# A change to a kernel

A Trainium2 kernel in raw Bass. Each change is traced through the code before it is run; then its result is given, and at the end why.

## The inputs

From the reference program:

~~~python
kernel_name = 'mk_dlrm_tower_d1_rec_r8_3f5d0b'
~~~

The reference program's inputs, by name, type and shape:

~~~text
dense_ctx: float32 [1024, 16]
ids: int32 [1024, 39]
tbl_0: float32 [1000, 16]
tbl_1: float32 [12500, 16]
tbl_2: float32 [1000, 16]
tbl_3: float32 [125000, 16]
tbl_4: float32 [12500, 16]
tbl_5: float32 [12500, 16]
tbl_6: float32 [125000, 16]
tbl_7: float32 [125000, 16]
tbl_8: float32 [12500, 16]
tbl_9: float32 [1000, 16]
tbl_10: float32 [12500, 16]
tbl_11: float32 [1250, 16]
tbl_12: float32 [12500, 16]
tbl_13: float32 [1000, 16]
tbl_14: float32 [1000, 16]
tbl_15: float32 [1000, 16]
tbl_16: float32 [125000, 16]
tbl_17: float32 [1000, 16]
tbl_18: float32 [125000, 16]
tbl_19: float32 [1000, 16]
tbl_20: float32 [1000, 16]
tbl_21: float32 [1250, 16]
tbl_22: float32 [125000, 16]
tbl_23: float32 [1000, 16]
tbl_24: float32 [1000, 16]
tbl_25: float32 [12500, 16]
tbl_26: float32 [12500, 16]
tbl_27: float32 [12500, 16]
tbl_28: float32 [1000, 16]
tbl_29: float32 [1250, 16]
tbl_30: float32 [125000, 16]
tbl_31: float32 [1000, 16]
tbl_32: float32 [12500, 16]
tbl_33: float32 [1000, 16]
tbl_34: float32 [1000, 16]
tbl_35: float32 [125000, 16]
tbl_36: float32 [1000, 16]
tbl_37: float32 [12500, 16]
tbl_38: float32 [1250, 16]
W_top1: float32 [400, 512]
b_top1: float32 [512]
W_top2: float32 [512, 256]
b_top2: float32 [256]
W_top3: float32 [256, 1]
L0_rec_w0: float32 [1521, 128]
L0_rec_w1: float32 [4992, 128]
L0_rec_w2: float32 [4992, 128]
L0_rec_b0: float32 [128]
L0_rec_b1: float32 [128]
L0_rec_b2: float32 [128]
~~~

## The kernel

This version passes the check below. Parts that the changes do not touch are left out, as marked.

~~~python
import numpy as np
import concourse.bass as bass
from concourse import mybir
from contextlib import ExitStack
B = 1024
M = 39
D = 16
O = 128
Q = 32
NQ = 4
R = 512
BT = R // D
NT = B // BT
NG = 9
NF = M - NQ * NG
C12 = NQ * NG + NF
C0 = NG + 1
TAIL = M - Q
HALF = TAIL // 2 + 1
XR = M + HALF - 1
BLK = 128
NB = B // BLK
TPB = BLK // BT
CTX = 16
F1, F2 = 512, 256
NH = B // R
S_FULL = NG
NS = S_FULL + NF
T_PART, T_B, T_A = range(3)
NT0 = 3
WIDE = 3
NZ = 4
NZH = 3
NZL = 2
NPJ = 2
MODES = {0: "VGGF", 1: "FFGVGGFVGGFVG", 2: "FFGVGGFVGGFVG"}
SPREADS = "sabcd"
class Chunk:
    def __init__(self, layer, c):
        self.layer, self.c, self.mode = layer, c, MODES[layer][c]
        if layer == 0:
            self.blocks = list(range(WIDE * c, min(WIDE * c + WIDE, C0)))
            self.spread = "s" if c < NG // WIDE else None
        elif c == 0:
            self.blocks = [NQ * NG + f for f in range(NF)]
            self.spread = None
        else:
            j, g = divmod(c - 1, NG // WIDE)
            self.blocks = [NQ * (g * WIDE + k) + j for k in range(WIDE)]
            self.slots = slice(g * WIDE, g * WIDE + WIDE)
            self.spread = SPREADS[1 + j]
        self.first, self.last = c == 0, c == len(MODES[layer]) - 1
def layer_chunks(layer):
    return [Chunk(layer, c) for c in range(len(MODES[layer]))]
class Part:
    def __init__(self, t):
        self.t = t
        static = isinstance(t, int)
        self.kind = "first" if static and t == 0 else "last" if static and t == NT else "middle"
        layers = {"first": [0, 1], "middle": [0, 2, 1], "last": [2]}[self.kind]
        self.chunks = [k for layer in layers for k in layer_chunks(layer)]
        self.before = [] if self.kind == "first" else layer_chunks(1)
    def count(self, what, r=0, at=None):
        t = self.t if at is None else at
        inside = self.before + self.chunks
        n = len(self.before)
        rel = sum(map(what, inside[n:n + r])) if r >= 0 else -sum(map(what, inside[n + r:n]))
        if self.kind == "first":
            return rel
        head = sum(map(what, layer_chunks(0) + layer_chunks(1)))
        every = head + sum(map(what, layer_chunks(2)))
        return t * every + (head - every + rel)
    def buffer(self, what, r, ring, like):
        return self.count(what, r, at=like) % ring
    def back(self, what, r, n):
        inside = self.before + self.chunks
        found = [k for k in range(len(self.before) + r) if what(inside[k])]
        if len(found) < n:
            assert self.kind == "first"
            return None
        return found[-n] - len(self.before)
    def get(self, r):
        inside = self.before + self.chunks
        k = r + len(self.before)
        return inside[k] if k >= 0 else None
def every(k):
    return 1
def split(k):
    return int(k.mode in "VG")
def by_vector(k):
    return int(k.mode == "V")
def by_pool(k):
    return int(k.mode == "G")
def starts_spread(k):
    return int(k.spread is not None and (k.c == (0 if k.layer == 0 else 1) or (k.layer and (k.c - 1) % (NG // WIDE) == 0)))
# ... lines 96 to 98 left out
SLOT_F, SLOT_S = {}, {}
# ... lines 100 to 104 left out
NWF, NWS = len(SLOT_F), len(SLOT_S)
NF0, NS0 = (sum(k[0] == 0 for k in s) for s in (SLOT_F, SLOT_S))
LAG = 2
TOP = F1 // 128 + F2 // 128 + 1
def cin_tower(nc, ids, tables, ctxT, w0a, w0b, wf, ws, cin_b, wt1, wt1c, bt1, wt2, bt2, wt3, out):
    fp32, fp32r, i32 = mybir.dt.float32, mybir.dt.float32r, mybir.dt.int32
    ALU, ACT, AX = mybir.AluOpType, mybir.ActivationFunctionType, mybir.AxisListType
    with ExitStack() as ctx:
        def sb(name, shape, dt=fp32):
            return ctx.enter_context(nc.sbuf_tensor(name, shape, dt))
        def sem(name):
            return ctx.enter_context(nc.semaphore(name))
        xt = nc.dram_tensor("xt_scratch", (NT, XR, R), fp32, kind="Internal").ap()
        idx = sb("idx", [BLK, M], i32)
        emb = sb("emb", [BLK, M * D])
        X = sb("X", [128, 2, NS, R])
        X0 = sb("X0", [128, NT0, R])
        Z = sb("Z", [128, NZ, WIDE, R])
        ZH = sb("ZH", [128, NZH, WIDE, R], fp32r)
        ZL = sb("ZL", [128, NZL, WIDE, R], fp32r)
        PA = sb("PA", [128, R])
        PB = sb("PB", [128, R])
        WF = sb("WF", [128, NWF, O])
        WH = sb("WH", [128, NWS, O], fp32r)
        WL = sb("WL", [128, NWS, O], fp32r)
        cb = sb("cb", [128, 3])
        ones = sb("ones", [128, 128])
        WT3 = sb("WT3", [128, F2 // 128])
        BT1 = sb("BT1", [128, F1 // 128])
        BT2 = sb("BT2", [128, F2 // 128])
        S = sb("S", [128, 3, B])
        ss = sb("ss", [128, 3, BT])
        sr = sb("sr", [128, 3, BT])
        root = sb("root", [128, 3, BT])
# ... lines 139 to 141 left out
        inv = sb("inv", [128, 3, BT])
# ... lines 143 to 145 left out
        WT1 = Xtop[:, cut[0]:cut[1]].rearrange("p (k n) -> p k n", k=3)
        WT1C = Xtop[0:CTX, cut[1]:cut[2]]
        WT2 = Xtop[:, cut[2]:cut[3]].rearrange("p (k n) -> p k n", n=F2)
        CT = Xtop[0:CTX, cut[3]:cut[4]]
        H1 = Xtop[:, cut[4]:cut[5]].rearrange("p (k n) -> p k n", n=R)
        Zall = Z[:].rearrange("p a b c -> p (a b c)")
        H2 = Zall[:, 0:F2 // 128 * R].rearrange("p (k n) -> p k n", n=R)
        Y = Zall[0:1, F2 // 128 * R:F2 // 128 * R + B]
        Xodd = X[:, 1, :, :].rearrange("p s r -> p (s r)")
        W0A, W0B = Xodd[:, 0:C0 * O], Xodd[:, C0 * O:2 * C0 * O]
        NWB = NWS - NS0
        half = NWB // 2 * O
        WSA, WSB = Zall[:, 0:half], Xodd[:, 2 * C0 * O:2 * C0 * O + NWB * O - half]
        def bank(name):
            return ctx.enter_context(nc.psum_tensor(name, [128, R], fp32))
        acc = [bank(f"acc{k}") for k in range(3)]
        sq = [bank(f"sq{k}") for k in range(3)]
        PJ = [bank(f"PJ{k}") for k in range(NPJ)]
        nrm = [sq[k][:, 0:BT] for k in range(3)]
        idx_in = sem("idx_in")
        gathered = sem("gathered")
        xt_written = sem("xt_written")
        steps_seen = sem("steps_seen")
        tiles_there = sem("tiles_there")
        x_loaded = [sem("x_loaded_even"), sem("x_loaded_odd")]
        x0_loaded = sem("x0_loaded")
        w0_in, ws_in, wf_in, wt_in = sem("w0_in"), sem("ws_in"), sem("wf_in"), sem("wt_in")
        w0_folded = sem("w0_folded")
        wh_ready = sem("wh_ready")
        w_ready = sem("w_ready")
        ones_ready = sem("ones_ready")
        spread_ready = sem("spread_ready")
        z_ready = sem("z_ready")
# ... lines 179 to 187 left out
        norm2 = [sem(f"norm2_{k}") for k in range(3)]
        rooted = [sem(f"rooted{k}") for k in range(3)]
        p0_ready = sem("p0_ready")
        s_ready = sem("s_ready")
        chain = sem("chain")
        top_ready = sem("top_ready")
        top_used = sem("top_used")
        y_out = sem("y_out")
        block = ctx.enter_context(nc.Block())
        def bc_d(a):
            return a.unsqueeze(2).to_broadcast([128, BT, D])
        def bd(a):
            return a.rearrange("p (b d) -> p b d", d=D)
        @block.gpsimd
        def _(pool):
            def fetch_indices(n):
                pool.dma_start(idx[:], ids[bass.ds(n * BLK, BLK), :]).then_inc(idx_in, 16)
                pool.wait_ge(idx_in, 16 * n + 16)
                pool.sem_inc(steps_seen, 1)
            def gather(fields):
                for f in fields:
                    nc.gpsimd.indirect_dma_start(
                        out=emb[:, f * D:(f + 1) * D], out_offset=None, in_=tables[f],
                        in_offset=bass.IndirectOffsetOnAxis(ap=idx[:, f:f + 1], axis=0),
                    ).then_inc(gathered, 16)
            def write_block(n):
                pool.wait_ge(gathered, 16 * M * n + 16 * M)
                pool.sem_inc(steps_seen, 1)
                for k in range(TPB):
                    at = (n * TPB + k) * (XR * R)
                    e = emb[k * BT:(k + 1) * BT, :].rearrange("b (m d) -> b m d", d=D)
                    pool.dma_start(bass.AP(xt.tensor, at, [[D, BT], [R, M], [1, D]]), e).then_inc(xt_written, 16)
                    pool.dma_start(bass.AP(xt.tensor, at + M * R, [[D, BT], [R, XR - M], [1, D]]),
                                   e[:, Q:Q + XR - M, :]).then_inc(xt_written, 16)
            def block_written(n):
                pool.wait_ge(xt_written, 32 * TPB * n + 32 * TPB)
                pool.sem_inc(tiles_there, TPB)
            def step(t, like, between=()):
                part = Part(t)
                between = dict(between)
                for r, k in enumerate(part.chunks):
                    if not by_pool(k):
                        continue
                    pool.wait_ge(zh_ready, part.count(split, r) + 1)
                    old = part.back(split, r, NZL)
                    if old is not None:
                        pool.wait_ge(used, part.count(every, old) + 1)
                    n = len(k.blocks)
                    z = Z[:, part.buffer(every, r, NZ, like), 0:n, :]
                    zh = ZHf[:, part.buffer(split, r, NZH, like), 0:n, :]
                    zl = ZL[:, part.buffer(split, r, NZL, like), 0:n, :]
                    nc.gpsimd.tensor_tensor(zl, z, zh, ALU.subtract).then_inc(zl_pool, 1)
                    work = between.pop(sum(map(by_pool, part.chunks[:r])), None)
                    if work:
                        work()
            fetch_indices(0)
            gather(range(M))
            write_block(0)
            block_written(0)
            step(0, 0)
            quarters = [range(M * k // 4, M * (k + 1) // 4) for k in range(4)]
            nper = sum(map(by_pool, Part(1).chunks))
            def lookups(n, k):
                fields = list(quarters[k])
                cuts = [fields[len(fields) * i // nper:len(fields) * (i + 1) // nper] for i in range(nper)]
                work = {i: (lambda g=g: gather(g)) for i, g in enumerate(cuts) if g}
                return work
            fetch_indices(1)
            gather(range(M))
            write_block(1)
            block_written(1)
            with pool.Fori(0, NB - 2) as i:
                fetch_indices(i + 2)
                for k in range(TPB):
                    step(TPB * i + 1 + k, 1 + k % 2, lookups(i + 2, k).items())
                write_block(i + 2)
                block_written(i + 2)
            done = TPB * (NB - 2)
            with pool.Fori(0, (NT - 2 - done) // 2) as i:
                step(2 * i + (done + 1), 1)
                step(2 * i + (done + 2), 2)
            step(NT - 1, 1)
            step(NT, 2)
        @block.sync
        def _(sp):
            def source(t, row, ap):
                return bass.AP(xt.tensor, t * (XR * R) + row * R, ap)
            def load_x(t, par):
                for q in range(NQ):
                    sp.dma_start(X[Q * q:Q * q + Q, par, 0:NG, :],
                                 source(t, q, [[0, Q], [NQ * R, NG], [1, R]])).then_inc(x_loaded[par], 16)
                sp.dma_start(X[:, par, S_FULL:NS, :],
                             source(t, NQ * NG, [[0, 128], [1, NF * R]])).then_inc(x_loaded[par], 16)
            def load_x0(t):
                for q in range(NQ):
                    slots = slice(T_PART, T_B + 1) if q < NF else slice(T_PART, T_PART + 1)
                    ap = [[R, Q], [0, 2], [1, R]] if q < NF else [[R, Q], [1, R]]
                    sp.dma_start(X0[Q * q:Q * q + Q, slots, :], source(t, 0, ap)).then_inc(x0_loaded, 16)
                rest = slice(Q * NF, Q * NF + HALF * TAIL)
                for dst, src in ((X0[0:Q * NF, T_A, :], source(t, NQ * NG, [[R, NF], [0, Q], [1, R]])),
                                 (X0[rest, T_A, :], source(t, Q, [[0, HALF], [R, TAIL], [1, R]])),
                                 (X0[rest, T_B, :], source(t, Q, [[R, HALF], [R, TAIL], [1, R]]))):
                    sp.dma_start(dst, src).then_inc(x0_loaded, 16)
            def step(t, par):
                part = Part(t)
                n0 = len(MODES[0])
                sp.wait_ge(tiles_there, t + 2)
                sp.wait_ge(z_ready, part.count(every, n0))
                load_x0(t + 1)
                sp.wait_ge(z_ready, part.count(every, n0 + len(MODES[2])))
                load_x(t + 1, 1 - par)
            sp.wait_ge(tiles_there, 1)
            sp.wait_ge(ones_ready, 1)
            load_x0(0)
            load_x(0, 0)
            sp.wait_ge(tiles_there, 2)
            sp.wait_ge(z_ready, len(MODES[0]))
            load_x0(1)
            sp.wait_ge(w_ready, 3)
            load_x(1, 1)
            with sp.Fori(0, (NT - 2) // 2) as i:
                step(2 * i + 1, 1)
                step(2 * i + 2, 0)
            last = Part(NT - 1)
            sp.wait_ge(z_ready, last.count(every, len(MODES[0]) + len(MODES[2])))
            for dst, src in ((WT1, wt1), (WT1C, wt1c), (WT2, wt2), (WT3[:], wt3), (BT1[:], bt1), (BT2[:], bt2),
                             (CT, ctxT)):
                sp.dma_start(dst, src).then_inc(wt_in, 16)
            sp.wait_ge(top_used, NH * TOP)
            sp.dma_start(out, Y).then_inc(y_out, 16)
            sp.wait_ge(y_out, 16)
        @block.scalar
        def _(act):
            def load(dst, src, s):
                act.dma_start(dst, src).then_inc(s, 16)
            load(W0A, w0a, w0_in)
            load(W0B, w0b, w0_in)
# ... lines 325 to 328 left out
            flat = WH[:].rearrange("p c o -> p (c o)")
            act.wait_ge(ws_in, 32)
            nc.scalar.copy(flat[:, NS0 * O:NS0 * O + half], WSA).then_inc(wh_ready, 1)
            nc.scalar.copy(flat[:, NS0 * O + half:NWS * O], WSB).then_inc(wh_ready, 1)
            act.wait_ge(w0_folded, 1)
            nc.scalar.copy(flat[:, 0:NS0 * O], W0A[:, 0:NS0 * O]).then_inc(wh_ready, 1)
            act.wait_ge(wf_in, 32)
            def upper(part, r, like):
                k = part.chunks[r]
                if not split(k):
                    return
                act.wait_ge(z_ready, part.count(every, r) + 1)
                old = part.back(split, r, NZH)
                if old is not None:
                    act.wait_ge(used, part.count(every, old) + 1)
                n = len(k.blocks)
                nc.scalar.copy(ZH[:, part.buffer(split, r, NZH, like), 0:n, :],
                               Z[:, part.buffer(every, r, NZ, like), 0:n, :]).then_inc(zh_ready, 1)
            def spread(part, r, like, src, quads=True):
                k = part.chunks[r]
                pj = PJ[part.buffer(starts_spread, r, NPJ, like)]
                old = part.back(starts_spread, r, NPJ)
                if old is not None:
                    act.wait_ge(z_ready, part.count(every, old) + NG // WIDE)
                if k.layer == 0:
                    nc.scalar.copy(pj[:], src).then_inc(spread_ready, NQ)
                    return
                j = SPREADS.index(k.spread) - 1
                for q in range(NQ):
                    nc.scalar.copy(pj[Q * q:Q * q + Q, :], src[Q * j:Q * j + Q, :]).then_inc(spread_ready, 1)
            def bias0(t):
                act.wait_ge(raw[0], t + 1)
                nc.scalar.activation(acc[0][:], acc[0][:], ACT.Identity, bias=cb[:, 0:1]).then_inc(biased[0], 1)
                act.wait_ge(biased[0], t + 1)
                nc.scalar.activation(sq[0][:], acc[0][:], ACT.Square).then_inc(squared[0], 1)
            def bias1(t):
                act.wait_ge(raw[1], t + 1)
                nc.scalar.activation(PB[:], acc[1][:], ACT.Identity, bias=cb[:, 1:2]).then_inc(biased[1], 1)
                act.wait_ge(biased[1], t + 1)
            def square1(t):
                nc.scalar.activation(sq[1][:], PB[:], ACT.Square).then_inc(squared[1], 1)
            def bias2(t):
                act.wait_ge(scaled2, t + 1)
                nc.scalar.activation(acc[2][:], acc[2][:], ACT.Identity, bias=cb[:, 2:3]).then_inc(biased[2], 1)
                act.wait_ge(biased[2], t + 1)
                nc.scalar.activation(sq[2][:], acc[2][:], ACT.Square).then_inc(squared[2], 1)
            def take_root(k, t):
                act.wait_ge(norm2[k], t + 1)
                nc.scalar.activation(root[:, k, :], nrm[k], ACT.Sqrt).then_inc(rooted[k], 1)
            def layer0_factor(t, like):
                act.wait_ge(x0_loaded, 16 * 7 * (t + 1))
                spread(Part(t), 0, like, X0[:, T_PART, :])
            def step(t, like, more=True):
                part = Part(t)
                n0, n2 = len(MODES[0]), len(MODES[2])
                def l2(c):
                    return n0 + c if part.kind == "middle" else c
                def l1(c):
                    return n0 + c if part.kind == "first" else n0 + n2 + c
                def spread1(j):
                    spread(part, l1(1 + j * 3), like, PA[:])
                def spread2(j):
                    spread(part, l2(1 + j * 3), like, PB[:])
# ... lines 392 to 397 left out
                else:
# ... lines 399 to 401 left out
                    for c in range(n2):
# ... lines 403 to 415 left out
                        if part.kind == "middle":
                            if c == 10:
                                act.wait_ge(p0_ready, t + 1)
                                spread1(0)
                            if c == 12:
                                spread1(1)
                if part.kind == "last":
                    bias2(t - 1)
                    take_root(2, t - 1)
                    return
                if part.kind == "first":
                    act.wait_ge(p0_ready, t + 1)
                    spread1(0)
                    spread1(1)
# ... lines 430 to 445 left out
                step(2 * i + 2, 2)
            step(NT - 1, 1, more=False)
            step(NT, 2)
            act.wait_ge(wt_in, 16 * 7)
            n = 0
            for h in range(NH):
                for H, bias, blocks in ((H1, BT1, F1 // 128), (H2, BT2, F2 // 128)):
                    for o in range(blocks):
                        n += 1
                        act.wait_ge(top_ready, n)
                        nc.scalar.activation(H[:, o, :], acc[n % 3][:], ACT.Relu,
                                             bias=bias[:, o:o + 1]).then_inc(top_used, 1)
                n += 1
                act.wait_ge(top_ready, n)
                nc.scalar.copy(Y[0:1, h * R:h * R + R], acc[n % 3][0:1, :]).then_inc(top_used, 1)
        @block.vector
        def _(dve):
            nc.vector.memset(X0[Q * NF:128, T_B:T_A + 1, :], 0.0).then_inc(chain, 1)
            dve.wait_ge(chain, 1)
            nc.vector.memset(ones[:], 1.0).then_inc(ones_ready, 1)
            dve.wait_ge(w0_in, 32)
            nc.vector.tensor_tensor(W0A[:, 0:NS0 * O], W0A[:, 0:NS0 * O], W0B[:, 0:NS0 * O],
                                    ALU.add).then_inc(w0_folded, 1)
# ... lines 469 to 473 left out
            for n, (a, b, src) in enumerate(cuts):
                dve.wait_ge(wh_ready, n + 1)
                nc.vector.tensor_tensor(lo[:, a:b], src, hi[:, a:b], ALU.subtract).then_inc(w_ready, 1)
            dve.wait_ge(w_ready, 3)
            def form(part, r, like, par):
                k = part.chunks[r]
                old = part.back(every, r, NZ)
                if old is not None:
                    if by_pool(part.get(old)):
                        dve.wait_ge(zl_pool, part.count(by_pool, old) + 1)
                    elif by_vector(part.get(old)):
                        dve.wait_ge(zl_vector, part.count(by_vector, old) + 1)
# ... lines 486 to 495 left out
                P = PA if k.layer == 1 else PB
# ... lines 497 to 505 left out
            def lower(part, r, like):
                k = part.get(r)
                if k is None or not by_vector(k):
                    return
                dve.wait_ge(zh_ready, part.count(split, r) + 1)
                old = part.back(split, r, NZL)
                if old is not None:
                    dve.wait_ge(used, part.count(every, old) + 1)
                n = len(k.blocks)
                nc.vector.tensor_tensor(ZL[:, part.buffer(split, r, NZL, like), 0:n, :],
# ... lines 516 to 518 left out
            LINK = 4
            def reduce(k, t, src):
                dve.wait_ge(squared[k], t + 1)
                nc.vector.reduce_sum(sr[:, k, :], bd(src), axis=AX.X)
                nc.vector.reduce_sum(ss[:, k, :], bd(sq[k][:]), axis=AX.X).then_inc(summed[k], 1)
            def invert(k, t, n):
                def link(ins, m):
                    ins.then_inc(chain, 1)
                    dve.wait_ge(chain, n + m)
                dve.wait_ge(rooted[k], t + 1)
                link(nc.vector.reciprocal(rr[:, k, :], root[:, k, :]), 1)
                link(nc.vector.scalar_tensor_tensor(ra[:, k, :], rr[:, k, :], -0.5, nrm[k], ALU.mult, ALU.mult), 2)
                link(nc.vector.tensor_tensor(rb[:, k, :], ra[:, k, :], rr[:, k, :], ALU.mult), 3)
                link(nc.vector.scalar_tensor_tensor(inv[:, k, :], rb[:, k, :], 1.5, rr[:, k, :], ALU.add, ALU.mult), 4)
            def keep_sums(k, t):
                return nc.vector.tensor_tensor(S[:, k, bass.ds(t * BT, BT)], sr[:, k, :], inv[:, k, :], ALU.mult)
            def norm0(t, n):
                invert(0, t, n)
                keep_sums(0, t)
                nc.vector.tensor_tensor(bd(PA[:]), bd(acc[0][:]), bc_d(inv[:, 0, :]), ALU.mult).then_inc(p0_ready, 1)
            def scale2(t):
                dve.wait_ge(raw[2], t + 1)
                nc.vector.tensor_tensor(bd(acc[2][:]), bd(acc[2][:]), bc_d(inv[:, 1, :]), ALU.mult).then_inc(scaled2, 1)
            def step(t, like, par=None, loads=None):
                part = Part(t)
                n0, n2, n1 = map(len, (MODES[0], MODES[2], MODES[1]))
                n = 1 + LINK + 3 * LINK * (t - 1)
                r = 0
                flushed = 0
                def advance(par):
                    nonlocal r
                    form(part, r, like, par)
                    if r - LAG >= flushed:
                        lower(part, r - LAG, like)
                    r += 1
                def flush():
                    nonlocal flushed
                    for c in range(r - LAG, r):
                        lower(part, c, like)
                    flushed = r
                if part.kind == "middle":
                    flushed = -LAG
                if part.kind != "last":
                    dve.wait_ge(x_loaded[par], loads * (16 * 5))
                    for c in range(n0):
                        advance(par)
                if part.kind == "first":
                    flush()
                    reduce(0, t, acc[0][:])
                    norm0(t, 1)
                else:
                    if part.kind == "last":
                        flush()
                    dve.wait_ge(biased[1], t)
                    for c in range(n2):
                        advance(1 if par is None else 1 - par)
                        if c == 4:
                            reduce(1, t - 1, PB[:])
                            if part.kind == "middle":
                                reduce(0, t, acc[0][:])
                        if c == 9:
                            invert(1, t - 1, n)
                            keep_sums(1, t - 1)
                            if part.kind == "middle":
                                norm0(t, n + LINK)
                if part.kind == "last":
                    flush()
                    scale2(t - 1)
                    reduce(2, t - 1, acc[2][:])
                    invert(2, t - 1, n + LINK)
                    keep_sums(2, t - 1).then_inc(s_ready, 1)
                    return
                dve.wait_ge(p0_ready, t + 1)
                for c in range(n1):
                    advance(par)
                    if part.kind == "middle":
                        if c == 4:
                            scale2(t - 1)
                        if c == 6:
                            reduce(2, t - 1, acc[2][:])
                        if c == 12:
                            invert(2, t - 1, n + 2 * LINK)
                            keep_sums(2, t - 1)
            step(0, 0, 0, 1)
            with dve.Fori(0, (NT - 2) // 2) as i:
                step(2 * i + 1, 1, 1, i + 1)
# ... lines 605 to 608 left out
        def _(pe):
            def products(part, r, like):
                k = part.chunks[r]
                a = acc[k.layer][:]
                n = len(k.blocks)
                def take(W, slot, z, first, last):
                    for j, b in enumerate(k.blocks):
                        ins = nc.tensor.matmul(a, W[:, slot[k.layer, b], :], z[:, j, :],
                                               start=first and j == 0, stop=last and j == n - 1)
                    return ins
                if not split(k):
                    pe.wait_ge(z_ready, part.count(every, r) + 1)
                    ins = take(WF, SLOT_F, Z[:, part.buffer(every, r, NZ, like)], k.first, k.last)
                else:
                    zh = ZH[:, part.buffer(split, r, NZH, like)]
                    pe.wait_ge(zh_ready, part.count(split, r) + 1)
                    take(WH, SLOT_S, zh, k.first, False)
                    take(WL, SLOT_S, zh, False, False)
# ... lines 627 to 630 left out
                    ins = take(WH, SLOT_S, ZL[:, part.buffer(split, r, NZL, like)], False, k.last)
                ins.then_inc(used, 1)
                if k.last:
                    pe.wait_ge(used, part.count(every, r) + 1)
                    pe.sem_inc(raw[k.layer], 1)
            def norm(k, t):
                pe.wait_ge(summed[k], t + 1)
                nc.tensor.matmul(nrm[k], ones[:], ss[:, k, :], start=True, stop=True).then_inc(norm2[k], 1)
            def step(t, like):
                part = Part(t)
                n0 = len(MODES[0])
                for r, k in enumerate(part.chunks):
                    if part.kind == "middle" and r == 0:
                        pe.wait_ge(p0_ready, t)
                    products(part, r, like)
                    if k.layer == 2 and k.c == 4:
                        norm(1, t - 1)
                        if part.kind == "middle":
                            norm(0, t)
                    if k.layer == 1 and k.c == 7 and part.kind == "middle":
                        norm(2, t - 1)
                    if part.kind == "first" and r == n0 - 1:
                        norm(0, t)
                if part.kind == "last":
                    norm(2, t - 1)
            pe.wait_ge(ones_ready, 1)
            pe.wait_ge(wf_in, 32)
            pe.wait_ge(w_ready, 3)
            step(0, 0)
            with pe.Fori(0, (NT - 2) // 2) as i:
                step(2 * i + 1, 1)
                step(2 * i + 2, 2)
            step(NT - 1, 1)
            step(NT, 2)
            pe.wait_ge(wt_in, 16 * 7)
            pe.wait_ge(s_ready, 1)
            n = 0
            def bank_of(n):
                if n > 3:
                    pe.wait_ge(top_used, n - 3)
                return acc[n % 3]
            for h in range(NH):
                cols = slice(h * R, h * R + R)
                for o in range(F1 // 128):
                    n += 1
                    a, u = bank_of(n), slice(o * 128, o * 128 + 128)
                    for k in range(3):
                        nc.tensor.matmul(a[:], WT1[:, k, u], S[:, k, cols], start=(k == 0), stop=False)
                    nc.tensor.matmul(a[:], WT1C[:, u], CT[:, cols], start=False, stop=True).then_inc(top_ready, 1)
                pe.wait_ge(top_used, n)
                for o in range(F2 // 128):
                    n += 1
                    a = bank_of(n)
                    for k in range(F1 // 128):
                        last = nc.tensor.matmul(a[:], WT2[:, k, o * 128:o * 128 + 128], H1[:, k, :],
                                                start=(k == 0), stop=(k == F1 // 128 - 1))
                    last.then_inc(top_ready, 1)
                pe.wait_ge(top_used, n)
                n += 1
                a = bank_of(n)
                for k in range(F2 // 128):
                    last = nc.tensor.matmul(a[0:1, :], WT3[:, k:k + 1], H2[:, k, :],
                                            start=(k == 0), stop=(k == F2 // 128 - 1))
                last.then_inc(top_ready, 1)
def layer0_rows():
    a = np.full((C0, 128), M * M)
    b = np.full((C0, 128), M * M)
    def put(block, p, m, h):
        a[block, p] = m * M + h
        if m != h:
            b[block, p] = h * M + m
    for m in range(NQ * NG):
        for h in range(min(m + 1, Q)):
            put(m // NQ, (m % NQ) * Q + h, m, h)
    for f in range(NF):
        for h in range(Q):
            put(NG, f * Q + h, NQ * NG + f, h)
    for k in range(HALF):
        for m in range(TAIL):
            put(NG, NF * Q + k * TAIL + m, Q + m, Q + (m + k) % TAIL)
    return a, b
def layer12_rows():
    r = np.empty((C12, 128), np.int64)
    p = np.arange(128)
    for g in range(NG):
        for j in range(NQ):
            r[NQ * g + j] = (NQ * g + p // Q) * O + Q * j + p % Q
    for f in range(NF):
        r[NQ * NG + f] = (NQ * NG + f) * O + p
    return r
def kernel(**inputs):
# ... lines 722 to 724 left out
    def blocks(w, rows):
        return w[rows].transpose(1, 0, 2).reshape(128, -1)
# ... lines 727 to 730 left out
    def part(slots, layers):
        rows = {1: given["L0_rec_w1"], 2: given["L0_rec_w2"]}
        return np.concatenate([blocks(rows[layer], r12[[b]]) for layer, b in slots if layer in layers], axis=1)
# ... lines 734 to 749 left out
    ap = {k[3:]: nc.dram_tensor(k, v.shape, mybir.dt.from_np(v.dtype), kind="ExternalInput").ap()
          for k, v in arrays.items()}
    out = nc.dram_tensor("out_y", (1, B), mybir.dt.float32, kind="ExternalOutput").ap()
# ... lines 753 to 757 left out
~~~

## The check

Each version is built for the chip and then run in the instruction-level simulator with its race detector on. The run must end, and the outputs must be finite and agree with the reference within bounds. A version can fail by a data race, a semaphore race, a deadlock, NaN or inf, wrong values, a read of memory that it has not written, or a refusal by the build. The simulator fills memory that was never written with NaN and refuses most reads of bytes that still belong to an earlier tile.

## Change 1, to the kernel above

~~~diff
--- before.py
+++ after.py
@@ -29,11 +29,11 @@
 T_PART, T_B, T_A = range(3)
 NT0 = 3
 WIDE = 3
-NZ = 4
+NZ = 5
 NZH = 3
-NZL = 2
+NZL = 3
 NPJ = 2
-MODES = {0: "VGGF", 1: "FFGVGGFVGGFVG", 2: "FFGVGGFVGGFVG"}
+MODES = {0: "VGFF", 1: "FGFGFGVGFGFGG", 2: "FFGGFGVGFGFGG"}
 SPREADS = "sabcd"
 class Chunk:
     def __init__(self, layer, c):
@@ -105,6 +105,7 @@
 NWF, NWS = len(SLOT_F), len(SLOT_S)
 NF0, NS0 = (sum(k[0] == 0 for k in s) for s in (SLOT_F, SLOT_S))
 LAG = 2
+TOP_SPLIT = F1 // 128
 TOP = F1 // 128 + F2 // 128 + 1
 def cin_tower(nc, ids, tables, ctxT, w0a, w0b, wf, ws, cin_b, wt1, wt1c, bt1, wt2, bt2, wt3, out):
     fp32, fp32r, i32 = mybir.dt.float32, mybir.dt.float32r, mybir.dt.int32
@@ -115,6 +116,7 @@
         def sem(name):
             return ctx.enter_context(nc.semaphore(name))
         xt = nc.dram_tensor("xt_scratch", (NT, XR, R), fp32, kind="Internal").ap()
+        S_all = nc.dram_tensor("sums_scratch", (3, O, B), fp32, kind="Internal").ap()
         idx = sb("idx", [BLK, M], i32)
         emb = sb("emb", [BLK, M * D])
         X = sb("X", [128, 2, NS, R])
@@ -132,7 +134,7 @@
         WT3 = sb("WT3", [128, F2 // 128])
         BT1 = sb("BT1", [128, F1 // 128])
         BT2 = sb("BT2", [128, F2 // 128])
-        S = sb("S", [128, 3, B])
+        sums = sb("sums", [128, 2, 3, BT])
         ss = sb("ss", [128, 3, BT])
         sr = sb("sr", [128, 3, BT])
         root = sb("root", [128, 3, BT])
@@ -148,6 +150,7 @@
         WT2 = Xtop[:, cut[2]:cut[3]].rearrange("p (k n) -> p k n", n=F2)
         CT = Xtop[0:CTX, cut[3]:cut[4]]
         H1 = Xtop[:, cut[4]:cut[5]].rearrange("p (k n) -> p k n", n=R)
+        S = X[:, 1, 0:3 * B // R, :].rearrange("p s r -> p (s r)").rearrange("p (k b) -> p k b", k=3)
         Zall = Z[:].rearrange("p a b c -> p (a b c)")
         H2 = Zall[:, 0:F2 // 128 * R].rearrange("p (k n) -> p k n", n=R)
         Y = Zall[0:1, F2 // 128 * R:F2 // 128 * R + B]
@@ -161,12 +164,12 @@
         acc = [bank(f"acc{k}") for k in range(3)]
         sq = [bank(f"sq{k}") for k in range(3)]
         PJ = [bank(f"PJ{k}") for k in range(NPJ)]
+        TB = [acc[0], acc[1], PJ[0]]
         nrm = [sq[k][:, 0:BT] for k in range(3)]
         idx_in = sem("idx_in")
         gathered = sem("gathered")
         xt_written = sem("xt_written")
         steps_seen = sem("steps_seen")
-        tiles_there = sem("tiles_there")
         x_loaded = [sem("x_loaded_even"), sem("x_loaded_odd")]
         x0_loaded = sem("x0_loaded")
         w0_in, ws_in, wf_in, wt_in = sem("w0_in"), sem("ws_in"), sem("wf_in"), sem("wt_in")
@@ -188,7 +191,9 @@
         norm2 = [sem(f"norm2_{k}") for k in range(3)]
         rooted = [sem(f"rooted{k}") for k in range(3)]
         p0_ready = sem("p0_ready")
-        s_ready = sem("s_ready")
+        sums_ready = [sem(f"sums_ready{k}") for k in range(3)]
+        sums_out = [sem(f"sums_out{k}") for k in range(3)]
+        s_in = [sem(f"s_in{h}") for h in range(NH)]
         chain = sem("chain")
         top_ready = sem("top_ready")
         top_used = sem("top_used")
@@ -200,28 +205,12 @@
             return a.rearrange("p (b d) -> p b d", d=D)
         @block.gpsimd
         def _(pool):
-            def fetch_indices(n):
-                pool.dma_start(idx[:], ids[bass.ds(n * BLK, BLK), :]).then_inc(idx_in, 16)
-                pool.wait_ge(idx_in, 16 * n + 16)
-                pool.sem_inc(steps_seen, 1)
             def gather(fields):
                 for f in fields:
                     nc.gpsimd.indirect_dma_start(
                         out=emb[:, f * D:(f + 1) * D], out_offset=None, in_=tables[f],
                         in_offset=bass.IndirectOffsetOnAxis(ap=idx[:, f:f + 1], axis=0),
                     ).then_inc(gathered, 16)
-            def write_block(n):
-                pool.wait_ge(gathered, 16 * M * n + 16 * M)
-                pool.sem_inc(steps_seen, 1)
-                for k in range(TPB):
-                    at = (n * TPB + k) * (XR * R)
-                    e = emb[k * BT:(k + 1) * BT, :].rearrange("b (m d) -> b m d", d=D)
-                    pool.dma_start(bass.AP(xt.tensor, at, [[D, BT], [R, M], [1, D]]), e).then_inc(xt_written, 16)
-                    pool.dma_start(bass.AP(xt.tensor, at + M * R, [[D, BT], [R, XR - M], [1, D]]),
-                                   e[:, Q:Q + XR - M, :]).then_inc(xt_written, 16)
-            def block_written(n):
-                pool.wait_ge(xt_written, 32 * TPB * n + 32 * TPB)
-                pool.sem_inc(tiles_there, TPB)
             def step(t, like, between=()):
                 part = Part(t)
                 between = dict(between)
@@ -240,34 +229,31 @@
                     work = between.pop(sum(map(by_pool, part.chunks[:r])), None)
                     if work:
                         work()
-            fetch_indices(0)
+            nper = sum(map(by_pool, Part(1).chunks))
+            thirds = [range(M * k // 3, M * (k + 1) // 3) for k in range(3)]
+            def lookups(k, slots):
+                fields = list(thirds[k])
+                cuts = [fields[len(fields) * i // slots:len(fields) * (i + 1) // slots] for i in range(slots)]
+                return [(i, lambda g=g: gather(g)) for i, g in enumerate(cuts) if g]
+            def four(t):
+                n = (t // TPB if isinstance(t, int) else t[0]) + 1
+                at = t if isinstance(t, int) else t[0] * TPB
+                pool.wait_ge(idx_in, 16 * n + 16)
+                pool.sem_inc(steps_seen, 1)
+                pool.wait_ge(xt_written, 32 * TPB * n)
+                pool.sem_inc(steps_seen, 1)
+                for k in range(3):
+                    like = 0 if isinstance(t, int) and k == 0 else 1 + (k + 1) % 2
+                    slots = sum(map(by_pool, Part(0).chunks)) if like == 0 else nper
+                    step(at + k, like, lookups(k, slots))
+                step(at + 3, 1)
+            pool.wait_ge(idx_in, 16)
             gather(range(M))
-            write_block(0)
-            block_written(0)
-            step(0, 0)
-            quarters = [range(M * k // 4, M * (k + 1) // 4) for k in range(4)]
-            nper = sum(map(by_pool, Part(1).chunks))
-            def lookups(n, k):
-                fields = list(quarters[k])
-                cuts = [fields[len(fields) * i // nper:len(fields) * (i + 1) // nper] for i in range(nper)]
-                work = {i: (lambda g=g: gather(g)) for i, g in enumerate(cuts) if g}
-                return work
-            fetch_indices(1)
-            gather(range(M))
-            write_block(1)
-            block_written(1)
-            with pool.Fori(0, NB - 2) as i:
-                fetch_indices(i + 2)
-                for k in range(TPB):
-                    step(TPB * i + 1 + k, 1 + k % 2, lookups(i + 2, k).items())
-                write_block(i + 2)
-                block_written(i + 2)
-            done = TPB * (NB - 2)
-            with pool.Fori(0, (NT - 2 - done) // 2) as i:
-                step(2 * i + (done + 1), 1)
-                step(2 * i + (done + 2), 2)
-            step(NT - 1, 1)
-            step(NT, 2)
+            four(0)
+            with pool.Fori(1, NB - 1) as i:
+                four((i,))
+            for t in range(TPB * (NB - 1), NT + 1):
+                step(t, 1 + (t + 1) % 2)
         @block.sync
         def _(sp):
             def source(t, row, ap):
@@ -288,31 +274,78 @@
                                  (X0[rest, T_A, :], source(t, Q, [[0, HALF], [R, TAIL], [1, R]])),
                                  (X0[rest, T_B, :], source(t, Q, [[R, HALF], [R, TAIL], [1, R]]))):
                     sp.dma_start(dst, src).then_inc(x0_loaded, 16)
-            def step(t, par):
+            def fetch_indices(n):
+                sp.dma_start(idx[:], ids[bass.ds(n * BLK, BLK), :]).then_inc(idx_in, 16)
+            def write_tiles(n, ks):
+                for k in ks:
+                    at = (n * TPB + k) * (XR * R)
+                    e = emb[k * BT:(k + 1) * BT, :].rearrange("b (m d) -> b m d", d=D)
+                    sp.dma_start(bass.AP(xt.tensor, at, [[D, BT], [R, M], [1, D]]), e).then_inc(xt_written, 16)
+                    sp.dma_start(bass.AP(xt.tensor, at + M * R, [[D, BT], [R, XR - M], [1, D]]),
+                                 e[:, Q:Q + XR - M, :]).then_inc(xt_written, 16)
+            def save_sums(k, t, par, before=True):
+                sp.wait_ge(sums_ready[k], t + 1)
+                sp.dma_start(S_all[k, :, bass.ds(t * BT, BT)], sums[:, par, k, :]).then_inc(sums_out[k], 16)
+            def load_sums(h):
+                sp.dma_start(S[:, :, h * R:h * R + R],
+                             S_all[:, :, h * R:h * R + R].rearrange("k p b -> p k b")).then_inc(s_in[h], 16)
+            def step(t, par, block=None, more=True):
                 part = Part(t)
                 n0 = len(MODES[0])
-                sp.wait_ge(tiles_there, t + 2)
-                sp.wait_ge(z_ready, part.count(every, n0))
-                load_x0(t + 1)
-                sp.wait_ge(z_ready, part.count(every, n0 + len(MODES[2])))
-                load_x(t + 1, 1 - par)
-            sp.wait_ge(tiles_there, 1)
+                for k, n in ((0, t), (1, t - 1), (2, t - 1)):
+                    if not isinstance(t, int) or n > 0:
+                        sp.wait_ge(sums_out[k], 16 * n)
+                if block is not None:
+                    sp.wait_ge(gathered, 16 * M * block + 16 * M)
+                    write_tiles(block, range(TPB))
+                    sp.wait_ge(xt_written, 32 * TPB * block + 32 * TPB)
+                if more:
+                    sp.wait_ge(z_ready, part.count(every, n0))
+                    load_x0(t + 1)
+                if part.kind == "first":
+                    sp.wait_ge(w_ready, 3)
+                    load_x(1, 1)
+                elif more:
+                    sp.wait_ge(z_ready, part.count(every, n0 + len(MODES[2])))
+                    load_x(t + 1, 1 - par)
+                if part.kind != "first":
+                    save_sums(1, t - 1, 1 - par)
+                save_sums(0, t, par)
+                if part.kind != "first":
+                    save_sums(2, t - 1, 1 - par)
+            fetch_indices(0)
+            sp.wait_ge(gathered, 16 * M)
+            write_tiles(0, [0])
+            sp.wait_ge(xt_written, 32)
             sp.wait_ge(ones_ready, 1)
             load_x0(0)
             load_x(0, 0)
-            sp.wait_ge(tiles_there, 2)
-            sp.wait_ge(z_ready, len(MODES[0]))
-            load_x0(1)
-            sp.wait_ge(w_ready, 3)
-            load_x(1, 1)
-            with sp.Fori(0, (NT - 2) // 2) as i:
-                step(2 * i + 1, 1)
-                step(2 * i + 2, 0)
+            write_tiles(0, range(1, TPB))
+            sp.wait_ge(xt_written, 32 * TPB)
+            fetch_indices(1)
+            for t in range(TPB):
+                step(t, t % 2, 1 if t == TPB - 1 else None)
+            fetch_indices(2)
+            with sp.Fori(1, NB - 2) as i:
+                for k in range(TPB):
+                    step(i * TPB + k, k % 2, i + 1 if k == TPB - 1 else None)
+                fetch_indices(i + 2)
+            for t in range(TPB * (NB - 2), NT - 1):
+                step(t, t % 2, NB - 1 if t == TPB * (NB - 1) - 1 else None)
             last = Part(NT - 1)
             sp.wait_ge(z_ready, last.count(every, len(MODES[0]) + len(MODES[2])))
             for dst, src in ((WT1, wt1), (WT1C, wt1c), (WT2, wt2), (WT3[:], wt3), (BT1[:], bt1), (BT2[:], bt2),
                              (CT, ctxT)):
                 sp.dma_start(dst, src).then_inc(wt_in, 16)
+            step(NT - 1, 1, more=False)
+            end = Part(NT)
+            sp.wait_ge(z_ready, end.count(every, len(end.chunks)))
+            load_sums(0)
+            save_sums(1, NT - 1, 1)
+            save_sums(2, NT - 1, 1)
+            for k in range(3):
+                sp.wait_ge(sums_out[k], 16 * NT)
+            load_sums(1)
             sp.wait_ge(top_used, NH * TOP)
             sp.dma_start(out, Y).then_inc(y_out, 16)
             sp.wait_ge(y_out, 16)
@@ -375,6 +408,18 @@
             def take_root(k, t):
                 act.wait_ge(norm2[k], t + 1)
                 nc.scalar.activation(root[:, k, :], nrm[k], ACT.Sqrt).then_inc(rooted[k], 1)
+            def top_blocks(which):
+                for n in which:
+                    h, o = divmod(n, TOP)
+                    act.wait_ge(top_ready, n + 1)
+                    if o < F1 // 128:
+                        ins = nc.scalar.activation(H1[:, o, :], TB[n % 3][:], ACT.Relu, bias=BT1[:, o:o + 1])
+                    elif o < TOP - 1:
+                        o -= F1 // 128
+                        ins = nc.scalar.activation(H2[:, o, :], TB[n % 3][:], ACT.Relu, bias=BT2[:, o:o + 1])
+                    else:
+                        ins = nc.scalar.copy(Y[0:1, h * R:h * R + R], TB[n % 3][0:1, :])
+                    ins.then_inc(top_used, 1)
             def layer0_factor(t, like):
                 act.wait_ge(x0_loaded, 16 * 7 * (t + 1))
                 spread(Part(t), 0, like, X0[:, T_PART, :])
@@ -421,6 +466,8 @@
                                 spread1(1)
                 if part.kind == "last":
                     bias2(t - 1)
+                    act.wait_ge(wt_in, 16 * 7)
+                    top_blocks(range(TOP_SPLIT))
                     take_root(2, t - 1)
                     return
                 if part.kind == "first":
@@ -446,18 +493,7 @@
                 step(2 * i + 2, 2)
             step(NT - 1, 1, more=False)
             step(NT, 2)
-            act.wait_ge(wt_in, 16 * 7)
-            n = 0
-            for h in range(NH):
-                for H, bias, blocks in ((H1, BT1, F1 // 128), (H2, BT2, F2 // 128)):
-                    for o in range(blocks):
-                        n += 1
-                        act.wait_ge(top_ready, n)
-                        nc.scalar.activation(H[:, o, :], acc[n % 3][:], ACT.Relu,
-                                             bias=bias[:, o:o + 1]).then_inc(top_used, 1)
-                n += 1
-                act.wait_ge(top_ready, n)
-                nc.scalar.copy(Y[0:1, h * R:h * R + R], acc[n % 3][0:1, :]).then_inc(top_used, 1)
+            top_blocks(range(TOP_SPLIT, NH * TOP))
         @block.vector
         def _(dve):
             nc.vector.memset(X0[Q * NF:128, T_B:T_A + 1, :], 0.0).then_inc(chain, 1)
@@ -530,11 +566,14 @@
                 link(nc.vector.scalar_tensor_tensor(ra[:, k, :], rr[:, k, :], -0.5, nrm[k], ALU.mult, ALU.mult), 2)
                 link(nc.vector.tensor_tensor(rb[:, k, :], ra[:, k, :], rr[:, k, :], ALU.mult), 3)
                 link(nc.vector.scalar_tensor_tensor(inv[:, k, :], rb[:, k, :], 1.5, rr[:, k, :], ALU.add, ALU.mult), 4)
-            def keep_sums(k, t):
-                return nc.vector.tensor_tensor(S[:, k, bass.ds(t * BT, BT)], sr[:, k, :], inv[:, k, :], ALU.mult)
-            def norm0(t, n):
+            def keep_sums(k, par, t=None):
+                if t is not None:
+                    dve.wait_ge(sums_out[k], 16 * (t - 1))
+                nc.vector.tensor_tensor(sums[:, par, k, :], sr[:, k, :], inv[:, k, :],
+                                        ALU.mult).then_inc(sums_ready[k], 1)
+            def norm0(t, par, n):
                 invert(0, t, n)
-                keep_sums(0, t)
+                keep_sums(0, par)
                 nc.vector.tensor_tensor(bd(PA[:]), bd(acc[0][:]), bc_d(inv[:, 0, :]), ALU.mult).then_inc(p0_ready, 1)
             def scale2(t):
                 dve.wait_ge(raw[2], t + 1)
@@ -565,7 +604,7 @@
                 if part.kind == "first":
                     flush()
                     reduce(0, t, acc[0][:])
-                    norm0(t, 1)
+                    norm0(t, par, 1)
                 else:
                     if part.kind == "last":
                         flush()
@@ -578,15 +617,15 @@
                                 reduce(0, t, acc[0][:])
                         if c == 9:
                             invert(1, t - 1, n)
-                            keep_sums(1, t - 1)
+                            keep_sums(1, *((1, t - 1) if par is None else (1 - par,)))
                             if part.kind == "middle":
-                                norm0(t, n + LINK)
+                                norm0(t, par, n + LINK)
                 if part.kind == "last":
                     flush()
                     scale2(t - 1)
                     reduce(2, t - 1, acc[2][:])
                     invert(2, t - 1, n + LINK)
-                    keep_sums(2, t - 1).then_inc(s_ready, 1)
+                    keep_sums(2, 1, t - 1)
                     return
                 dve.wait_ge(p0_ready, t + 1)
                 for c in range(n1):
@@ -598,7 +637,7 @@
                             reduce(2, t - 1, acc[2][:])
                         if c == 12:
                             invert(2, t - 1, n + 2 * LINK)
-                            keep_sums(2, t - 1)
+                            keep_sums(2, 1 - par)
             step(0, 0, 0, 1)
             with dve.Fori(0, (NT - 2) // 2) as i:
                 step(2 * i + 1, 1, 1, i + 1)
@@ -652,7 +691,35 @@
                     if part.kind == "first" and r == n0 - 1:
                         norm(0, t)
                 if part.kind == "last":
+                    top_blocks(range(TOP_SPLIT))
                     norm(2, t - 1)
+            def top_blocks(which):
+                for n in which:
+                    h, o = divmod(n, TOP)
+                    if o == 0:
+                        pe.wait_ge(s_in[h], 16)
+                        if h == 0:
+                            pe.wait_ge(wt_in, 16 * 7)
+                    if o == F1 // 128 or o == TOP - 1:
+                        pe.wait_ge(top_used, n)
+                    elif n > 2:
+                        pe.wait_ge(top_used, n - 2)
+                    a = TB[n % 3]
+                    if o < F1 // 128:
+                        u, cols = slice(o * 128, o * 128 + 128), slice(h * R, h * R + R)
+                        for k in range(3):
+                            nc.tensor.matmul(a[:], WT1[:, k, u], S[:, k, cols], start=(k == 0), stop=False)
+                        last = nc.tensor.matmul(a[:], WT1C[:, u], CT[:, cols], start=False, stop=True)
+                    elif o < TOP - 1:
+                        u = slice((o - F1 // 128) * 128, (o - F1 // 128) * 128 + 128)
+                        for k in range(F1 // 128):
+                            last = nc.tensor.matmul(a[:], WT2[:, k, u], H1[:, k, :],
+                                                    start=(k == 0), stop=(k == F1 // 128 - 1))
+                    else:
+                        for k in range(F2 // 128):
+                            last = nc.tensor.matmul(a[0:1, :], WT3[:, k:k + 1], H2[:, k, :],
+                                                    start=(k == 0), stop=(k == F2 // 128 - 1))
+                    last.then_inc(top_ready, 1)
             pe.wait_ge(ones_ready, 1)
             pe.wait_ge(wf_in, 32)
             pe.wait_ge(w_ready, 3)
@@ -662,36 +729,7 @@
                 step(2 * i + 2, 2)
             step(NT - 1, 1)
             step(NT, 2)
-            pe.wait_ge(wt_in, 16 * 7)
-            pe.wait_ge(s_ready, 1)
-            n = 0
-            def bank_of(n):
-                if n > 3:
-                    pe.wait_ge(top_used, n - 3)
-                return acc[n % 3]
-            for h in range(NH):
-                cols = slice(h * R, h * R + R)
-                for o in range(F1 // 128):
-                    n += 1
-                    a, u = bank_of(n), slice(o * 128, o * 128 + 128)
-                    for k in range(3):
-                        nc.tensor.matmul(a[:], WT1[:, k, u], S[:, k, cols], start=(k == 0), stop=False)
-                    nc.tensor.matmul(a[:], WT1C[:, u], CT[:, cols], start=False, stop=True).then_inc(top_ready, 1)
-                pe.wait_ge(top_used, n)
-                for o in range(F2 // 128):
-                    n += 1
-                    a = bank_of(n)
-                    for k in range(F1 // 128):
-                        last = nc.tensor.matmul(a[:], WT2[:, k, o * 128:o * 128 + 128], H1[:, k, :],
-                                                start=(k == 0), stop=(k == F1 // 128 - 1))
-                    last.then_inc(top_ready, 1)
-                pe.wait_ge(top_used, n)
-                n += 1
-                a = bank_of(n)
-                for k in range(F2 // 128):
-                    last = nc.tensor.matmul(a[0:1, :], WT3[:, k:k + 1], H2[:, k, :],
-                                            start=(k == 0), stop=(k == F2 // 128 - 1))
-                last.then_inc(top_ready, 1)
+            top_blocks(range(TOP_SPLIT, NH * TOP))
 def layer0_rows():
     a = np.full((C0, 128), M * M)
     b = np.full((C0, 128), M * M)
~~~

### Trace

1. The diff, hunk by hunk.
 - `NZ` 4→5, `NZL` 2→3, new `MODES`: rings Z and ZL, the WF/WH/WL slots.
 - `TOP_SPLIT = 4`.
 - DRAM `S_all`. SBUF `S` is replaced by `sums` [128,2,3,32] plus an `S` view of X odd, slots 0..5.
 - `TB = [acc[0], acc[1], PJ[0]]` replaces the three acc banks in the top.
 - `tiles_there` and `s_ready` go; `sums_ready`, `sums_out`, `s_in` come.
 - Pool: loses index fetches and tile writes; gathers in thirds through `four`.
 - SP: gains `fetch_indices`, `write_tiles`, `save_sums`, `load_sums`.
 - ACT and PE: `top_blocks`, the first four inside the last step.
 - DVE: `keep_sums` writes `sums`.

2. Rings. Chunks per tile: 4+13+13 = 30, and 30 % 5 = 0, so Z slots are the same for every middle step. Splits: 2+8+8 = 18, and 18 % 3 = 0 for ZH and ZL. Spreads: 9 per tile over 2 banks, so parity matters. Pool passes `like` 0,1,2,1 for t=0..3 and 2,1,2,1 later; its rings are invariant anyway.

3. Weight staging. Split blocks are 6+24+24 = 54, so NWB=48 and half=3072. X odd holds 2560+3072 = 5632 of 6144 elements, and WSA needs 3072 of Z's 7680. It fits. WF has 4+15+15 = 34 blocks. The lines that fold layer 0's F part are partly left out; `NF0` and `NS0` are computed from the modes.

4. Space, bytes per partition. idx+emb 2652, X 49152, X0 6144, Z 30720, ZH and ZL 36864, PA/PB 4096, WF 17408, WH/WL 55296, small constants 556, sums 768. That is 203656. Six [3,32] statistics (ss, sr, root, inv, and presumably two or three unseen) add up to 2688, giving about 206344. The Trainium skill's SBUF page leaves about 208 KiB = 212992. The same sum for the old version is near 210184, so the new one is smaller.

5. Index and gather handshake. SP fetches index block 0; Pool waits `idx_in` 16 and gathers. SP waits `gathered` 624, writes tile 0, waits 32, loads tile 0, writes tiles 1..3, waits 128, then `fetch_indices(1)`. Can this overwrite idx under a gather? No: `gathered` 624 was the full count of 39 gathers.
 `four(0)` has n=1: it waits `idx_in` 32 and `xt_written` 128, so emb is free. Steps 0..2 issue 39 gathers: 8 slots, then 15 and 15, and the last cut of 13 fields ends at 13. Middle, i=3: n=4, waits 80 and 512, t=12..15. SP writes block 4 in step 15, after waiting `gathered` 624*5. Last i=6: block 7 is gathered at t=24..26 and written by SP at t=27, before `load_x0(28)`. Pool then does 28..32. Every tile runs once.

6. Can SP and Pool lock? Step 3 of SP waits for gathers placed in Pool steps 0..2; tile 3's X was loaded in SP step 2, and Pool step 2 needs only tile 2. `fetch_indices(2)` comes after SP step 3, whose saves need DVE step 3 and Pool's `step(3)`. Pool issues `step(3)` before waiting `idx_in` 48. No cycle.

7. Is `sums` overwritten while a save reads it? Tile t and t+2 share a buffer. For k=0, SP step t waits `sums_out[0]` ≥ 16t before `load_x(t+1)`, and DVE step t+1 waits `x_loaded`. So tile t-1's save has landed before norm0(t+1). For k=1 and 2, step t waits 16(t-1), covering tile t-2, and DVE step t+1 writes tile t. It closes. In DVE step 32 there is no load, and `keep_sums(k, 1, 31)` waits 16*30, covering tile 29. Those saves were issued in SP step 30, so the wait ends.

8. Could different increments meet those waits? The DMA page warns about two DMAs in flight on one semaphore. SP step t waits all earlier saves of k before issuing the next. The exception is the end: `save_sums(1, 31)` may fly with tile 30's. The remaining wait is `16 * NT`, the full total. DVE's 480 wait for k=1 precedes its own `sums_ready` 32, hence the last save; the 480 is already complete when tile 30's is issued.

9. SP progress. Step t ends on `sums_ready[2]` ≥ t, made at layer 1 c=12 of DVE step t. Tile t+1 is loaded earlier in the same SP step, so DVE step t+1 can start. Step 31 with `more=False` skips loads but does save (1,30), (0,31), (2,30).

10. `S` over X odd. Who still reads it? Tile 31's layers, the last being layer 2 in step 32. SP waits `end.count(every, 13)` = 960-13+13 = 960, all chunks formed, before `load_sums(0)`. That load reads columns 0..511, tiles 0..15, whose saves were waited. `load_sums(1)` follows `sums_out` ≥ 512 for all k. In-flight saves touch columns from 960 up, disjoint. The weights and H1 take 1536+512+1024+1024+2048 = 6144, one parity of X. Xtop's own line is left out; the wait for 934 before the weight loads frees the even half.

11. Banks of the early top. PE runs blocks 0..3 after tile 31's layer 2 products.
 - acc0: its last DVE read is norm0(31), before the z's that PE consumed.
 - acc1: read by `bias1(31)`, before PB existed for layer 2.
 - PJ0: the spreads of Part(32) are numbered 284..287; 286 is the last in PJ0, and all forms are complete once PE has passed every product.
 DVE, and ACT outside its `top_blocks`, meanwhile use acc2 and sq2, other banks; ACT's `top_blocks` wait `top_ready` before each read of a top bank, and PE waits `top_used` before it writes one again, so the PSUM page's collision rule is met.

12. Top reuse. n=3 waits `top_used` 1 (block 0 evacuated); n=4 waits 4 (all H1); n=5 waits 3 for bank 2; n=6 waits 6; n=7 waits 5, where bank 1 was last used by n=4; n=13 waits 13. ACT's H1 for h=1 waits `top_ready` 8, after PE's reads in n=4,5; the skill's TensorE page has matmuls complete in order. H2 and Y over Z are written only from n=4, with all Z readers finished.

13. Last-step cycle? DVE scale2 ← raw[2] ← PE before its top. ACT bias2, then blocks 0..3, then root. PE block 3 ← ACT block 0 ← bias2 ← scale2. PE norm(2) ← summed[2] ← bias2's square. DVE invert ← root. SP issued `load_sums(0)` before the saves that need this. It is acyclic.

14. `lower` with new modes: V at c=6 is lowered at c=8, and form reaches its slot again at c=11. Layer 0's V at r=0 is lowered at r=2. PE stops at norm(1) after c=4 and at norm(2) after c=7, when DVE has already done or can do the reduces. ACT's order there is left out, but five Z slots only loosen it.

15. Weighing. No fault was followed to a failure. The riskiest access is `load_sums(0)` into X odd, closed by `sp.wait_ge(z_ready, end.count(every, len(end.chunks)))`; next is PJ0 as a top bank, closed by PE's waits on all of tile 31's products. The unseen weight and ACT lines leave some doubt. The forecast is a pass.

Verdict before the run: it passes the check (chance of passing: 84 in 100).

### Result

The version passed the check.

## Why change 1 passed

A near version failed with a data race:

~~~text
RaceCondition: Single-core race (core 0)
WRITE(sums) without proper synchronization with prior op READ(sums) that updates sums_out1 to 480, but this WRITE only waited on sums_out1 >= 464. The prior op is SDMA packets on HWDGE queue of SP (qSPDynamicHW) engines 0,1,2,3,4,5,6,7,8,9,10,11,12,13,14,15 (#544 on engine 0).
Prior Instruction I-1819 :  SP DMACopy wait:S[sums_ready1]>=30 out=[dt.float32@sums_scratch_set+132000:[[1024, 128], [1, 32]]] in=[dt.float32@sums_set+128:[[192, 128], [1, 32]]] queue=qSPDynamicHW mode=Copy oob_is_err=True cce_op=AluOpType.bypass single_packet=False ant_dge_precooked=True  update:S[sums_out1]+=16
[cut]
~~~

From that version to this one:

~~~diff
--- before.py
+++ after.py
@@ -293,4 +293,7 @@
                 part = Part(t)
                 n0 = len(MODES[0])
+                for k, n in ((0, t), (1, t - 1), (2, t - 1)):
+                    if not isinstance(t, int) or n > 0:
+                        sp.wait_ge(sums_out[k], 16 * n)
                 if block is not None:
                     sp.wait_ge(gathered, 16 * M * block + 16 * M)
@@ -564,5 +567,7 @@
                 link(nc.vector.tensor_tensor(rb[:, k, :], ra[:, k, :], rr[:, k, :], ALU.mult), 3)
                 link(nc.vector.scalar_tensor_tensor(inv[:, k, :], rb[:, k, :], 1.5, rr[:, k, :], ALU.add, ALU.mult), 4)
-            def keep_sums(k, par):
+            def keep_sums(k, par, t=None):
+                if t is not None:
+                    dve.wait_ge(sums_out[k], 16 * (t - 1))
                 nc.vector.tensor_tensor(sums[:, par, k, :], sr[:, k, :], inv[:, k, :],
                                         ALU.mult).then_inc(sums_ready[k], 1)
@@ -613,5 +618,5 @@
                         if c == 9:
                             invert(1, t - 1, n)
-                            keep_sums(1, 1 if par is None else 1 - par)
+                            keep_sums(1, *((1, t - 1) if par is None else (1 - par,)))
                             if part.kind == "middle":
                                 norm0(t, par, n + LINK)
@@ -621,5 +626,5 @@
                     reduce(2, t - 1, acc[2][:])
                     invert(2, t - 1, n + LINK)
-                    keep_sums(2, 1)
+                    keep_sums(2, 1, t - 1)
                     return
                 dve.wait_ge(p0_ready, t + 1)
~~~

The easiest break is parity reuse in `sums`, since tiles t and t+2 share bytes. The near run names it. The read is the save with `wait:S[sums_ready1]>=30`, DRAM offset 132000 = 131072 + 29*32 and SBUF offset 128 = 96 + 32: k=1, tile 29, parity 1. It raises `sums_out1` to 480. The printed part of the message does not name the writer. After tile 29, only tile 31 writes the k=1, parity 1 bytes, so the writer is `keep_sums` for tile 31 in the last DVE step, which has no `x_loaded` wait.

Now `dve.wait_ge(sums_out[k], 16 * (t - 1))` with t=31 demands 480 for k=1 and k=2. Inside the loop, `sp.wait_ge(sums_out[k], 16 * n)` stands before `load_x(t + 1, 1 - par)`, and DVE waits `x_loaded` before writing that parity again. It also keeps two unfinished saves off one semaphore. The exception is the end: saves 30 and 31 for k=1 and k=2 may overlap, but the later wait is for `16 * NT`, 512, the full total.

The deciding rule comes from the DMA skill page and the message: a DMA's full completion count, here 480 and not 464, shows that it has finished with its bytes. Why the near version had reached 464 is not explained by printed lines. No chip run is shown.

The trace in hindsight. The forecast was right. Step 7 decided it: it found the shared parity, the missing load in step 32 and the 480 wait covering tile 29, which is the read in the near message. Step 8 handled the shared semaphore.

Step 4 is false at "Six [3,32] statistics": the printed code uses seven (`ss`, `sr`, `root`, `rr`, `ra`, `rb`, `inv`), and 7*384 = 2688. Its total of 206344 stands.

Step 3 leaned on the unseen weight folding, step 10 on the unseen Xtop line, and step 14 on the unseen ACT order. The pass settles those doubts for the simulator.

To carry over. When a resident buffer becomes a two-way ring drained by DMA, match each overwrite to the completion count of the save two tiles back, and check separately the last trip, where the load that carried this order is absent.
